# A change to a kernel

A Trainium2 kernel in raw Bass. Each change is traced through the code before it is run; then its result is given, and at the end why.

## The inputs

From the reference program:

~~~python
kernel_name = 'mk_dlrm_tower_d1_rec_r8_35d7d6'
~~~

The reference program's inputs, by name, type and shape:

~~~text
r_dense_t: float32 [512, 256]
ids: int32 [512, 26]
tbl_0: float32 [1000, 64]
tbl_1: float32 [1000, 64]
tbl_2: float32 [1000, 64]
tbl_3: float32 [1000, 64]
tbl_4: float32 [125000, 64]
tbl_5: float32 [1250, 64]
tbl_6: float32 [12500, 64]
tbl_7: float32 [12500, 64]
tbl_8: float32 [1250, 64]
tbl_9: float32 [1250, 64]
tbl_10: float32 [1000, 64]
tbl_11: float32 [125000, 64]
tbl_12: float32 [12500, 64]
tbl_13: float32 [1000, 64]
tbl_14: float32 [1250, 64]
tbl_15: float32 [1250, 64]
tbl_16: float32 [1250, 64]
tbl_17: float32 [125000, 64]
tbl_18: float32 [12500, 64]
tbl_19: float32 [1000, 64]
tbl_20: float32 [1250, 64]
tbl_21: float32 [1250, 64]
tbl_22: float32 [12500, 64]
tbl_23: float32 [1000, 64]
tbl_24: float32 [12500, 64]
tbl_25: float32 [12500, 64]
W_top1: float32 [768, 512]
b_top1: float32 [512]
W_top2: float32 [512, 256]
b_top2: float32 [256]
W_top3: float32 [256, 1]
L0_rec_Wd: float32 [128, 256]
L0_rec_gd: float32 [128]
L0_rec_bd: float32 [128]
L0_rec_Ws: float32 [128, 64]
L0_rec_gs: float32 [128]
L0_rec_bs: float32 [128]
L0_rec_Wsi: float32 [32, 26]
L0_rec_gsi: float32 [32]
L0_rec_bsi: float32 [32]
L0_rec_Wl: float32 [512, 528]
L0_rec_gl: float32 [512]
L0_rec_bl: float32 [512]
~~~

## The kernel

This version passes the check below. Parts that the changes do not touch are left out, as marked.

~~~python
from contextlib import ExitStack
import concourse.bass as bass
import numpy as np
from concourse import mybir
P = 128
BATCH, N_SPARSE, D_SPARSE, D_DENSE = 512, 26, 64, 256
E, PROJ, MAXD, DIMS_IN_USE = 128, 32, 512, 384
H1, H2 = 512, 256
EPS = 1e-5
QUARTERS = 4
QB = BATCH // QUARTERS
UNITS = 8
UB = QB // UNITS
TILES = QB * N_SPARSE // P
PERIOD = TILES // 2
BLOCK = 4
GROUPS = QB // BLOCK
BT = BLOCK * PROJ
BW = BT + BLOCK + 1
HALVES = 2
HB = UB // BLOCK // HALVES
KD = D_DENSE // P
KZ = DIMS_IN_USE // P
KTOP = KZ + KD
K1, K2 = H1 // P, H2 // P
XROWS = 2 * PROJ + 2
QT = P // PROJ
PAIR_TILES = PROJ // QT
RELAY = 2
def chunk_pairs():
    need = [-(-(UB * N_SPARSE * (u + 1)) // (2 * P)) for u in range(UNITS)]
    return [(a, b) for a, b in zip([0] + need[:-1], need)]
def segments():
    out, col = [], 0
    for u in range(UNITS // 2):
        segs = []
        lo, hi = UB * u, UB * (u + 1)
        for t in range(PERIOD):
            first = max(lo, t * P // N_SPARSE)
            last = min(hi - 1, (t * P + P - 1) // N_SPARSE)
            if first <= last:
                segs.append((t, first - lo, last - first + 1, col))
                col += (last - first + 1) * PROJ
        out.append(segs)
    return out, col
CHUNKS = chunk_pairs()
MIX, MIX_COLS = segments()
def pair_rows():
    return [(k % PROJ, QT * kt + k // PROJ) for kt in range(PAIR_TILES) for k in range(P)]
def tower(nc, tables, ids, bases, eye, ws, wmix, gs, bs, dense, wd, gd, bd, wl, wlx, gpq, bpq, fold, foldx, xscale,
          w1, b1, w2, b2, w3, gl, bl, out):
    f32, i32 = mybir.dt.float32, mybir.dt.int32
    ALU, ACT, AX = mybir.AluOpType, mybir.ActivationFunctionType, mybir.AxisListType
    ctx = ExitStack()
    with ctx:
        def sb(name, shape, dt=f32):
            return ctx.enter_context(nc.sbuf_tensor(name, shape, dt))
        def bank(name):
            return ctx.enter_context(nc.psum_tensor(name, [P, 512], f32))
        def sem(name):
            return ctx.enter_context(nc.semaphore(name))
# ... lines 62 to 74 left out
        mix_sb = sb("mix_sb", [P, MIX_COLS // PROJ, PROJ])
        mix_mean = sb("mix_mean", [P, MIX_COLS // PROJ])
        gs_sb = sb("gs_sb", [E, 1])
        bs_rep = sb("bs_rep", [N_SPARSE, E])
# ... lines 79 to 82 left out
        std2 = sb("std2", [E, 2, UB])
# ... lines 84 to 86 left out
        pairsT = sb("pairsT", [P, PAIR_TILES, QB])
        extraT = sb("extraT", [P, QB])
# ... lines 89 to 100 left out
        eps = sb("eps", [P, 1])
        wl_sb = sb("wl_sb", [P, PAIR_TILES, MAXD])
        wlx_sb = sb("wlx_sb", [PROJ, MAXD])
        wx = sb("wx", [XROWS, MAXD])
# ... lines 105 to 111 left out
        b1_sb = sb("b1_sb", [P, K1])
# ... lines 113 to 130 left out
        pZ = [bank("pZ0"), bank("pZ1")]
        pW = bank("pW")
        ids_in = sem("ids_in")
        ws_in = sem("ws_in")
        dense_in = sem("dense_in")
        mix_in = sem("mix_in")
        wl_in = sem("wl_in")
        top_in = sem("top_in")
        rows_ready = sem("rows_ready")
        consts_ready = sem("consts_ready")
        ws_steps = sem("ws_steps")
        mix_steps = sem("mix_steps")
        mix_ready = sem("mix_ready")
# ... lines 144 to 161 left out
        gathered = [sem(f"gathered{u}") for u in range(UNITS)]
# ... lines 163 to 178 left out
        cross_copied = sem("cross_copied")
        relaid = sem("relaid")
        linked = sem("linked")
# ... lines 182 to 188 left out
        top1_done = sem("top1_done")
# ... lines 190 to 192 left out
        top3_done = sem("top3_done")
        pW_free = sem("pW_free")
        y_out = sem("y_out")
        def after(eng, semaphore, value):
            if not (isinstance(value, int) and value <= 0):
                eng.wait_ge(semaphore, value)
        def quarters(eng, step, last_lag):
            for s in range(UNITS):
                step(0, s)
            with eng.Fori(1, QUARTERS) as i:
                for s in range(UNITS):
                    step(i, s)
            for s in range(last_lag + 1):
                step(QUARTERS, s)
        def unit(i, s, lag):
            q, u = (i, s - lag) if s >= lag else (i - 1, s - lag + UNITS)
            if isinstance(i, int) and (q < 0 or q >= QUARTERS):
                return None
            return q, u
        def quarter_step(i, s, at):
            return s == at and not (isinstance(i, int) and i == 0)
        LAG_Y, LAG_YN, LAG_A, LAG_Y2, LAG_T, LAG_Z = 1, 2, 2, 3, 4, 5
        SLOT_RELAY, SLOT_LINK, SLOT_TOP = (1, 4), 6, 7
        LINK_SPLIT = 5
        block = ctx.enter_context(nc.Block())
        @block.gpsimd
        def _(pool):
            pool.wait_ge(rows_ready, 1)
            for q in range(QUARTERS):
                for u in range(UNITS):
                    lo, hi = 2 * CHUNKS[u][0], 2 * CHUNKS[u][1]
                    after(pool, transposed, UNITS * (q - 1) + u + 1)
                    for t in range(lo, hi):
                        c = q * TILES + t
                        nc.gpsimd.indirect_dma_start(
                            emb[:, t, :], None, tables[:, :],
                            bass.IndirectOffsetOnAxis(rows_sb[:, c:c + 1], 0)).then_inc(gathered[u], 16)
        @block.sync
        def _(sp):
            sp.dma_start(ids_sb[:, :], ids).then_inc(ids_in, 16)
            sp.dma_start(bases_sb[:, :], bases).then_inc(ids_in, 16)
            sp.dma_start(ws_sb[:, :, :], ws).then_inc(ws_in, 16)
            sp.dma_start(eye_sb[:, :], eye).then_inc(ws_in, 16)
            sp.dma_start(mix_sb[:, :, :], wmix).then_inc(mix_in, 16)
            sp.dma_start(gs_sb[:, :], gs).then_inc(mix_in, 16)
            sp.dma_start(bs_rep[:, :], bs.broadcast_to([N_SPARSE, E])).then_inc(mix_in, 16)
            sp.dma_start(dense_sb[:, :, :], dense).then_inc(dense_in, 16)
            sp.dma_start(wd_sb[:, :, :], wd).then_inc(dense_in, 16)
            sp.dma_start(gd_sb[:, :], gd).then_inc(dense_in, 16)
            sp.dma_start(bd_sb[:, :], bd).then_inc(dense_in, 16)
            sp.dma_start(wl_sb[:, :, :], wl).then_inc(wl_in, 16)
            sp.dma_start(wlx_sb[:, :], wlx).then_inc(wl_in, 16)
            sp.dma_start(gpq_sb[:, :, :], gpq).then_inc(wl_in, 16)
            sp.dma_start(bpq_sb[:, :, :], bpq).then_inc(wl_in, 16)
            sp.dma_start(fold_sb[:, :, :], fold).then_inc(wl_in, 16)
            sp.dma_start(foldx_sb[:, :], foldx).then_inc(wl_in, 16)
            sp.dma_start(xscale_sb[:, :], xscale).then_inc(wl_in, 16)
            sp.dma_start(w1_sb[:, :, :], w1).then_inc(top_in, 16)
            sp.dma_start(b1_sb[:, :], b1).then_inc(top_in, 16)
            sp.dma_start(w2_sb[:, :, :], w2).then_inc(top_in, 16)
            sp.dma_start(b2_sb[:, :], b2).then_inc(top_in, 16)
            sp.dma_start(w3_sb[:, :], w3).then_inc(top_in, 16)
            sp.dma_start(gl_sb[:, :], gl).then_inc(top_in, 16)
            sp.dma_start(bl_sb[:, :], bl).then_inc(top_in, 16)
            sp.wait_ge(pW_free, QUARTERS + 1)
            sp.dma_start(out, y_all[:, :, :]).then_inc(y_out, 16)
            sp.wait_ge(y_out, 16)
        @block.tensor
        def _(pe):
            def project_x():
                pe.wait_ge(dense_in, 64)
                for t in range(QUARTERS):
                    for k in range(KD):
                        mm = nc.tensor.matmul(pW[:, E * t:E * (t + 1)], dense_sb[:, k, P * t:P * (t + 1)],
                                              wd_sb[:, k, :], start=k == 0, stop=k == KD - 1)
                mm.then_inc(x_projected, 1)
            def prepare_shift():
                pe.wait_ge(mix_ready, 1)
                nc.tensor.matmul(pZ[0][:, 0:PROJ], bs_rep[:, :], mix_sb[0:N_SPARSE, 0, :],
                                 start=True, stop=True).then_inc(shift_made, 1)
            def transpose_x():
                pe.wait_ge(x_normed, 1)
                for t in range(QUARTERS):
                    mm = nc.tensor.transpose(pZ[1][:, P * t:P * (t + 1)], xn[:, t, :], eye_sb[:, :])
                mm.then_inc(x_transposed, 1)
            def sum_x():
                pe.wait_ge(shift_ready, 1)
                pe.wait_ge(x_ready, 1)
                nc.tensor.matmul(pZ[0][0:1, :], ones[:, :], xT[:, :, :, :].rearrange("e q b g -> e (q b g)"),
                                 start=True, stop=True).then_inc(sx_made, 1)
            def prepare_link():
                pe.wait_ge(fold_ready, 1)
                for k in range(PAIR_TILES):
                    nc.tensor.matmul(pW[0:XROWS, :], fold_sb[:, k, :], wl_sb[:, k, :], start=k == 0, stop=False)
                nc.tensor.matmul(pW[0:XROWS, :], foldx_sb[:, :], wlx_sb[:, :],
                                 start=False, stop=True).then_inc(wx_made, 1)
            def prepare_top():
                pe.wait_ge(top_in, 112)
                pe.wait_ge(wx_ready, 1)
                for c in range(K1):
                    for k in range(KZ):
                        mm = nc.tensor.matmul(pW[:, c:c + 1], w1_sb[:, k, P * c:P * (c + 1)], bl_sb[:, k:k + 1],
                                              start=k == 0, stop=k == KZ - 1)
                mm.then_inc(bias1_made, 1)
            def stage_t(q, u):
                n = UNITS * q + u
                lo, hi = CHUNKS[u]
                pe.wait_ge(gathered[u], 32 * (hi - lo) * (q + 1))
                after(pe, embT_ready, n)
                for j in range(lo, hi):
                    mm = nc.tensor.transpose(pT[:, P * (j - lo):P * (j - lo + 1)],
                                             emb[:, 2 * j:2 * j + 2, :].rearrange("p t d -> p (t d)"), eye_sb[:, :])
                mm.then_inc(transposed, 1)
            def stage_y(q, u):
                n = UNITS * q + u
                lo, hi = CHUNKS[u]
                pe.wait_ge(embT_ready, n + 1)
                after(pe, yn_ready, n - 1)
                for j in range(hi - lo):
                    mm = nc.tensor.matmul(pY[u % 2][:, 2 * E * j:2 * E * (j + 1)], embT[:, u % 2, P * j:P * (j + 1)],
                                          ws_sb[:, :, :].rearrange("p t e -> p (t e)"), start=True, stop=True)
                mm.then_inc(projected, 1)
            def stage_a(q, u):
                n = UNITS * q + u
                pe.wait_ge(yn_ready, n + 1)
                if isinstance(q, int) and q == 0 and u < len(MIX):
                    pe.wait_ge(mix_ready, u + 1)
                after(pe, y2_ready, n - 1)
                segs = MIX[u % len(MIX)]
                for t, first, count, col in segs:
                    tile = PERIOD * (u // len(MIX)) + t
                    mm = nc.tensor.matmul(
                        pA[u % 2][:, PROJ * first:PROJ * (first + count)], yn[:, tile, :],
                        mix_sb[:, col // PROJ:col // PROJ + count, :].rearrange("p b c -> p (b c)"),
                        start=t == segs[0][0], stop=t == segs[-1][0], skip_group_check=True)
                mm.then_inc(mixed, 1)
            def stage_z(q, u):
                n = UNITS * q + u
                pe.wait_ge(t_ready, n + 1)
                pe.wait_ge(x_placed, n + 1)
                if isinstance(q, int) and n == 0:
                    pe.wait_ge(sx_ready, 1)
                for h in range(HALVES):
                    after(pe, cross_copied, HALVES * (n - 1) + h + 1)
                    for j in range(HB):
                        block_tx = tx[:, u % 2, HB * h + j]
                        mm = nc.tensor.matmul(pZ[h][:, BW * j:BW * (j + 1)], block_tx[:, 0:BT],
                                              block_tx, start=True, stop=True)
                    mm.then_inc(cross_done, 1)
            def link_first(q):
                pe.wait_ge(relaid, RELAY * (q + 1) + 1)
                pe.wait_ge(pW_free, q + 1)
                for k in range(LINK_SPLIT):
                    nc.tensor.matmul(pW[:, :], pairsT[:, k, :], wl_sb[:, k, :], start=k == 0, stop=False)
            def link_rest(q):
                for k in range(LINK_SPLIT, PAIR_TILES):
                    nc.tensor.matmul(pW[:, :], pairsT[:, k, :], wl_sb[:, k, :], start=False, stop=False)
                nc.tensor.matmul(pW[:, :], extraT[0:XROWS, :], wx[:, :], start=False, stop=True).then_inc(linked, 1)
            def transpose_z(q):
                pe.wait_ge(z_ready, q + 1)
                for k in range(KZ):
                    mm = nc.tensor.transpose(pW[:, P * k:P * (k + 1)], zn[:, P * k:P * (k + 1)], eye_sb[:, :])
                mm.then_inc(z_transposed, 1)
            def top1(q):
                pe.wait_ge(hz_ready, q + 1)
                for c in range(K1):
                    for k in range(KTOP):
                        rhs = hz[:, k, :] if k < KZ else dense_sb[:, k - KZ, bass.ts(q, QB)]
                        mm = nc.tensor.matmul(pW[:, QB * c:QB * (c + 1)], w1_sb[:, k, P * c:P * (c + 1)], rhs,
                                              start=k == 0, stop=k == KTOP - 1)
                mm.then_inc(top1_done, 1)
            def top2(q):
                pe.wait_ge(h1_ready, q + 1)
                for c in range(K2):
                    for k in range(K1):
                        mm = nc.tensor.matmul(pW[:, QB * c:QB * (c + 1)], w2_sb[:, k, P * c:P * (c + 1)], h1[:, k, :],
                                              start=k == 0, stop=k == K1 - 1)
                mm.then_inc(top2_done, 1)
            def top3(q):
                pe.wait_ge(h2_ready, q + 1)
                for k in range(K2):
                    mm = nc.tensor.matmul(pW[0:1, 0:QB], w3_sb[:, k:k + 1], h2[:, k, :],
                                          start=k == 0, stop=k == K2 - 1)
                mm.then_inc(top3_done, 1)
            def step(i, s):
                if quarter_step(i, s, SLOT_TOP):
                    transpose_z(i - 1)
                if (at := unit(i, s, LAG_Z)):
                    stage_z(*at)
                if (at := unit(i, s, 0)):
                    stage_t(*at)
                if isinstance(i, int) and i == 0:
                    if s == 1:
                        pe.wait_ge(ws_steps, 3)
                if quarter_step(i, s, SLOT_TOP):
                    top1(i - 1)
                if quarter_step(i, s, SLOT_LINK):
                    link_rest(i - 1)
                if (at := unit(i, s, LAG_Y)):
                    stage_y(*at)
                if isinstance(i, int) and i == 0:
                    if s == 0:
                        project_x()
                    if s == 1:
                        prepare_shift()
                    if s == 2:
                        transpose_x()
                    if s == 3:
                        sum_x()
                if (at := unit(i, s, LAG_A)):
                    stage_a(*at)
                if isinstance(i, int) and i == 0:
                    if s == 5:
                        prepare_link()
                    if s == 6:
                        prepare_top()
                if quarter_step(i, s, SLOT_TOP):
                    top2(i - 1)
                    top3(i - 1)
                if quarter_step(i, s, SLOT_LINK - 1):
                    link_first(i - 1)
            pe.wait_ge(ws_in, 32)
            quarters(pe, step, UNITS - 1)
        @block.scalar
        def _(act):
            def root_x():
                act.wait_ge(x_stats, 2 * QUARTERS)
                act.activation(xstd[:, :], xmv[:, :, 1], ACT.Sqrt, bias=eps[:, :]).then_inc(x_std, 1)
            def make_sx():
                act.wait_ge(sx_made, 1)
                act.activation(sx[:, :], pZ[0][0:1, :], ACT.Copy).then_inc(sx_ready, 1)
            def copy_embT(q, u):
                n = UNITS * q + u
                w = P * (CHUNKS[u][1] - CHUNKS[u][0])
                act.wait_ge(transposed, n + 1)
                after(act, projected, n - 1)
                act.activation(embT[:, u % 2, 0:w], pT[:, 0:w], ACT.Copy).then_inc(embT_ready, 1)
            def square1(q, u):
                n = UNITS * q + u
                w = 2 * (CHUNKS[u][1] - CHUNKS[u][0])
                act.wait_ge(projected, n + 1)
                after(act, std1_ready, n - 1)
                for t in range(w):
                    a = act.activation(sq1[:, u % 2, t, :], pY[u % 2][:, E * t:E * (t + 1)], ACT.Square, accum_out=ss1[:, u % 2, t:t + 1])
                a.then_inc(summed1, 1)
            def root1(q, u):
                n = UNITS * q + u
                w = 2 * (CHUNKS[u][1] - CHUNKS[u][0])
                act.wait_ge(summed1, n + 1)
                after(act, rstd1_ready, n - 1)
                act.activation(std1[:, u % 2, 0:w], ss1[:, u % 2, 0:w], ACT.Sqrt, bias=eps[:, :],
                               scale=1.0 / E).then_inc(std1_ready, 1)
            def square2(q, u):
                n = UNITS * q + u
                act.wait_ge(y2_ready, n + 1)
                after(act, summed2, n - 1)
                act.activation(sq2[:, u % 2], y2[:, u % 2], ACT.Square).then_inc(squared2, 1)
            def root2(q, u):
                n = UNITS * q + u
                act.wait_ge(summed2, n + 1)
                after(act, rstd2_ready, n - 1)
                act.activation(std2[:, u % 2], ss2[:, u % 2], ACT.Sqrt, bias=eps[:, :],
                               scale=1.0 / PROJ).then_inc(std2_ready, 1)
            def copy_cross(q, u):
                n = UNITS * q + u
                for h in range(HALVES):
                    act.wait_ge(cross_done, HALVES * n + h + 1)
                    if u % (UNITS // RELAY) == 0 and h == 0:
                        after(act, relaid, RELAY * (q - 1) + u // (UNITS // RELAY) + 2)
                    g = (UB // BLOCK) * u + HB * h
                    act.activation(crossed[:, :, g:g + HB].rearrange("p c g -> p g c"),
                                   pZ[h][:, 0:HB * BW].rearrange("p (g c) -> p g c", c=BW),
                                   ACT.Copy).then_inc(cross_copied, 1)
            def root_link(q):
                act.wait_ge(link_mean, q + 1)
                act.activation(wstd[:, :], wmv[:, 1:2], ACT.Sqrt, bias=eps[:, :]).then_inc(link_std, 1)
            def copy_hz(q):
                act.wait_ge(z_transposed, q + 1)
                act.activation(hz[:, :, :], pW[:, 0:KZ * QB].rearrange("p (k b) -> p k b", b=QB),
                               ACT.Copy).then_inc(hz_ready, 1)
            def relu1(q):
                act.wait_ge(top1_done, q + 1)
                act.wait_ge(pW_free, 1)
                for c in range(K1):
                    a = act.activation(h1[:, c, :], pW[:, QB * c:QB * (c + 1)], ACT.Relu, bias=bias1[:, c:c + 1])
                a.then_inc(h1_ready, 1)
            def relu2(q):
                act.wait_ge(top2_done, q + 1)
                for c in range(K2):
                    a = act.activation(h2[:, c, :], pW[:, QB * c:QB * (c + 1)], ACT.Relu, bias=b2_sb[:, c:c + 1])
                a.then_inc(h2_ready, 1)
            def step(i, s):
                if quarter_step(i, s, SLOT_TOP):
                    copy_hz(i - 1)
                if (at := unit(i, s, LAG_Y)):
                    copy_embT(*at)
                if (at := unit(i, s, LAG_Y2)):
                    square2(*at)
                if (at := unit(i, s, LAG_Z)):
                    copy_cross(*at)
                if quarter_step(i, s, SLOT_TOP):
                    relu1(i - 1)
                if (at := unit(i, s, LAG_Y)):
                    square1(*at)
                    root1(*at)
                if isinstance(i, int) and i == 0:
                    if s == 1:
                        root_x()
                    if s == 4:
                        make_sx()
                if quarter_step(i, s, SLOT_TOP):
                    relu2(i - 1)
                if quarter_step(i, s, SLOT_LINK):
                    root_link(i - 1)
                if (at := unit(i, s, LAG_Y2)):
                    root2(*at)
            act.wait_ge(consts_ready, 1)
            quarters(act, step, UNITS - 1)
        @block.vector
        def _(dve):
            V = nc.vector
            def prepare():
                V.memset(ones[:, :], 1.0)
                V.memset(tx[:, :, :, BW - 1:BW], 1.0)
                V.memset(extraT[2 * PROJ:3 * PROJ, :], 1.0).then_inc(relaid, 1)
                V.memset(eps[:, :], EPS).then_inc(consts_ready, 1)
                dve.wait_ge(ids_in, 32)
                V.tensor_tensor(rows_sb[:, :], ids_sb[:, :], bases_sb[:, :], ALU.add).then_inc(rows_ready, 1)
                dve.wait_ge(ws_in, 32)
                V.tensor_reduce(ws_mean[:, :], ws_sb[:, :, :], AX.X, ALU.add).then_inc(ws_steps, 1)
                dve.wait_ge(ws_steps, 1)
                V.tensor_scalar(ws_mean[:, :], ws_mean[:, :], 1.0 / E, None, ALU.mult).then_inc(ws_steps, 1)
                dve.wait_ge(ws_steps, 2)
                V.tensor_tensor(ws_sb[:, :, :], ws_sb[:, :, :], ws_mean[:, :, None].broadcast_to([P, 2, E]),
                                ALU.subtract).then_inc(ws_steps, 1)
            def centre_mix(u):
                first = MIX[u][0][3] // PROJ
                last = (MIX[u + 1][0][3] if u + 1 < len(MIX) else MIX_COLS) // PROJ
                part, mean = mix_sb[:, first:last, :], mix_mean[:, first:last]
                dve.wait_ge(mix_in, 48)
                V.tensor_reduce(mean, part, AX.X, ALU.add).then_inc(mix_steps, 1)
                dve.wait_ge(mix_steps, 2 * u + 1)
                V.tensor_scalar(mean, mean, 1.0 / PROJ, None, ALU.mult).then_inc(mix_steps, 1)
                dve.wait_ge(mix_steps, 2 * u + 2)
                V.tensor_tensor(part, part, mean[:, :, None].broadcast_to([P, last - first, PROJ]),
                                ALU.subtract).then_inc(mix_ready, 1)
            def stats_x():
                dve.wait_ge(x_projected, 1)
                for t in range(QUARTERS):
                    V.bn_stats(xstat[:, t, :], pW[:, E * t:E * (t + 1)]).then_inc(x_stats, 1)
                dve.wait_ge(x_stats, QUARTERS)
                for t in range(QUARTERS):
                    V.bn_aggr(xmv[:, t, :], xstat[:, t, :]).then_inc(x_stats, 1)
            def norm_x():
                dve.wait_ge(x_std, 1)
                V.reciprocal(xrstd[:, :], xstd[:, :]).then_inc(x_rstd, 1)
                dve.wait_ge(x_rstd, 1)
                for t in range(QUARTERS):
                    v = V.tensor_scalar(xn[:, t, :], pW[:, E * t:E * (t + 1)], xmv[:, t, 0:1], xrstd[:, t:t + 1],
                                        ALU.subtract, ALU.mult)
                v.then_inc(x_normed, 1)
            def affine_x():
                dve.wait_ge(x_transposed, 1)
                V.tensor_scalar(xT[:, :, :, :].rearrange("e q b g -> e (q b g)"), pZ[1][:, :], gd_sb[:, :],
                                bd_sb[:, :], ALU.mult, ALU.add).then_inc(x_ready, 1)
            def make_shift():
                dve.wait_ge(shift_made, 1)
                V.tensor_copy(shift[:, :], pZ[0][:, 0:PROJ]).then_inc(shift_ready, 1)
            def fold_link():
                dve.wait_ge(wl_in, 112)
                V.tensor_tensor(gg[:, :], gpq_sb[:, 0, :], gpq_sb[:, 1, :], ALU.mult).then_inc(gg_ready, 1)
                V.scalar_tensor_tensor(fold_sb[:, :, XROWS - 1], bpq_sb[:, 0, :], float(E), bpq_sb[:, 1, :],
                                       ALU.mult, ALU.mult).then_inc(fold_ready, 1)
            def scale_link():
                dve.wait_ge(wx_made, 1)
                V.tensor_scalar(wx[:, :], pW[0:XROWS, :], xscale_sb[:, :], None, ALU.mult).then_inc(wx_ready, 1)
            def scale_wl(tiles):
                dve.wait_ge(gg_ready, 1)
                for k in tiles:
                    V.tensor_scalar(wl_sb[:, k, :], wl_sb[:, k, :], gg[:, k:k + 1], None,
                                    ALU.mult).then_inc(wl_ready, 1)
            def scale_top():
                dve.wait_ge(bias1_made, 1)
                dve.wait_ge(top_in, 112)
                V.tensor_tensor(bias1[:, :], pW[:, 0:K1], b1_sb[:, :], ALU.add).then_inc(pW_free, 1)
                for k in range(KZ):
                    V.tensor_scalar(w1_sb[:, k, :], w1_sb[:, k, :], gl_sb[:, k:k + 1], None,
                                    ALU.mult).then_inc(w1_ready, 1)
            def invert1(q, u):
                n = UNITS * q + u
                w = 2 * (CHUNKS[u][1] - CHUNKS[u][0])
                dve.wait_ge(std1_ready, n + 1)
                after(dve, yn_ready, n - 1)
                V.reciprocal(rstd1[:, u % 2, 0:w], std1[:, u % 2, 0:w]).then_inc(rstd1_ready, 1)
            def norm1(q, u):
                n = UNITS * q + u
                lo, hi = 2 * CHUNKS[u][0], 2 * CHUNKS[u][1]
                w = hi - lo
                dve.wait_ge(rstd1_ready, n + 1)
                after(dve, mixed, n - UNITS + 2)
                V.tensor_tensor(yn[:, lo:hi, :], pY[u % 2][:, 0:w * E].rearrange("p (t e) -> p t e", e=E),
                                rstd1[:, u % 2, 0:w, None].broadcast_to([P, w, E]), ALU.mult).then_inc(yn_ready, 1)
            def affine2(q, u):
                n = UNITS * q + u
                dve.wait_ge(mixed, n + 1)
                after(dve, squared2, n - 1)
                after(dve, t_ready, n - 1)
                V.scalar_tensor_tensor(y2[:, u % 2], pA[u % 2][:, :].rearrange("e (b c) -> e b c", c=PROJ),
                                       gs_sb[:, :], shift[:, None, :].broadcast_to([E, UB, PROJ]),
                                       ALU.mult, ALU.add).then_inc(y2_ready, 1)
            def sum2(q, u):
                n = UNITS * q + u
                dve.wait_ge(squared2, n + 1)
                after(dve, std2_ready, n - 1)
                V.tensor_reduce(ss2[:, u % 2], sq2[:, u % 2], AX.X, ALU.add).then_inc(summed2, 1)
            def invert2(q, u):
                n = UNITS * q + u
                dve.wait_ge(std2_ready, n + 1)
                after(dve, t_ready, n - 1)
                V.reciprocal(rstd2[:, u % 2], std2[:, u % 2]).then_inc(rstd2_ready, 1)
            def place_x(q, u):
                n = UNITS * q + u
                after(dve, cross_done, HALVES * (n - 1))
                g = (UB // BLOCK) * u
                V.tensor_copy(tx[:, u % 2, :, BT:BT + BLOCK],
                              xT[:, q, :, g:g + UB // BLOCK].rearrange("e b g -> e g b")
                              if isinstance(q, int) else
                              xT[:, bass.ds(q, 1), :, g:g + UB // BLOCK].rearrange("e o b g -> e (o g) b")
                              ).then_inc(x_placed, 1)
            def norm2(q, u):
                n = UNITS * q + u
                dve.wait_ge(rstd2_ready, n + 1)
                V.tensor_tensor(tx[:, u % 2, :, 0:BT].rearrange("e g (b c) -> e g b c", b=BLOCK),
                                y2[:, u % 2].rearrange("e (g b) c -> e g b c", b=BLOCK),
                                rstd2[:, u % 2].rearrange("e (g b) -> e g b", b=BLOCK)[:, :, :, None]
                                .broadcast_to([E, UB // BLOCK, BLOCK, PROJ]), ALU.mult).then_inc(t_ready, 1)
            def relay(q, part):
                width = GROUPS // RELAY
                groups = slice(width * part, width * (part + 1))
                dve.wait_ge(cross_copied, HALVES * (UNITS * q + UNITS // RELAY * (part + 1)))
                for b4 in range(BLOCK):
                    rows, at = slice(PROJ * b4, PROJ * (b4 + 1)), GROUPS * b4 + width * part
                    for j in range(QT):
                        V.tensor_copy(pairsT[PROJ * j:PROJ * (j + 1), :, at:at + width],
                                      crossed[rows, PROJ * b4 + j:PROJ * (b4 + 1):QT, groups])
                    V.tensor_copy(extraT[0:PROJ, at:at + width], crossed[rows, BT + b4, groups])
                    last = V.tensor_copy(extraT[PROJ:2 * PROJ, at:at + width], crossed[rows, BW - 1, groups])
                if part == RELAY - 1:
                    last = V.tensor_copy(extraT[2 * PROJ:2 * PROJ + 1, :],
                                         sx[0:1, QB * q:QB * (q + 1)] if isinstance(q, int) else sx[0:1, bass.ts(q, QB)])
                last.then_inc(relaid, 1)
            def link_norm(q):
                dve.wait_ge(linked, q + 1)
                V.bn_stats(wstat[:, :], pW[:, :]).then_inc(link_stats, 1)
                dve.wait_ge(consts_ready, 1)
                dve.wait_ge(link_stats, q + 1)
                V.bn_aggr(wmv[:, :], wstat[:, :]).then_inc(link_mean, 1)
                dve.wait_ge(link_std, q + 1)
                V.reciprocal(wrstd[:, :], wstd[:, :]).then_inc(link_rstd, 1)
                dve.wait_ge(link_rstd, q + 1)
                V.tensor_scalar(zn[:, :], pW[:, 0:DIMS_IN_USE], wmv[:, 0:1], wrstd[:, :],
                                ALU.subtract, ALU.mult).then_inc(z_ready, 1)
            def copy_y(q):
                dve.wait_ge(top3_done, q + 1)
                y_q = y_all[:, q, :] if isinstance(q, int) else y_all[:, bass.ds(q, 1), :].rearrange("o q b -> o (q b)")
                V.tensor_scalar(y_q, pW[0:1, 0:QB], 1.0, None, ALU.mult).then_inc(pW_free, 1)
            def step(i, s):
                first = isinstance(i, int) and i == 0
                if first and s == 1:
                    stats_x()
                if first and s == 2:
                    norm_x()
                    make_shift()
                if first and s == 3:
                    affine_x()
                if first and s == 5:
                    fold_link()
                if first and s == 6:
                    scale_link()
                    scale_wl(range(0, PAIR_TILES // 2))
                if first and s == 7:
                    scale_top()
                    scale_wl(range(PAIR_TILES // 2, PAIR_TILES))
                if (at := unit(i, s, LAG_Y2)):
                    affine2(*at)
                if (at := unit(i, s, LAG_YN)):
                    invert1(*at)
                    norm1(*at)
                if (at := unit(i, s, LAG_T)):
                    invert2(*at)
                    place_x(*at)
                    norm2(*at)
                if quarter_step(i, s, SLOT_LINK):
                    link_norm(i - 1)
                if (at := unit(i, s, LAG_Y2)):
                    sum2(*at)
                if first and s < len(MIX) - 1:
                    centre_mix(s + 1)
                for part in range(RELAY):
                    if quarter_step(i, s, SLOT_RELAY[part]):
                        relay(i - 1, part)
                if quarter_step(i, s, SLOT_TOP):
                    copy_y(i - 1)
            prepare()
            centre_mix(0)
            quarters(dve, step, UNITS - 1)
def kernel(**inputs):
    import concourse.bacc as bacc
    from concourse.bass_utils import run_bass_kernel_spmd
    a = {name: np.asarray(value) for name, value in inputs.items()}
# ... lines 703 to 705 left out
    bases = np.tile(starts, BATCH).reshape(QUARTERS * TILES, P).T
# ... lines 707 to 709 left out
    wmix = np.zeros((P, MIX_COLS // PROJ, PROJ), f32)
    for u, segs in enumerate(MIX):
        for t, first, count, col in segs:
# ... lines 713 to 719 left out
    wl = np.zeros((PAIR_TILES * P, MAXD), f32)
# ... lines 721 to 735 left out
    def k_tiles(w):
        return w.reshape(-1, P, *w.shape[1:]).swapaxes(0, 1)
# ... lines 738 to 744 left out
        "b1": k_tiles(a["b_top1"]), "w2": k_tiles(a["W_top2"]), "b2": k_tiles(a["b_top2"]),
# ... lines 746 to 750 left out
    args = [nc.dram_tensor(k, v.shape, mybir.dt.from_np(v.dtype), kind="ExternalInput").ap() for k, v in arrays.items()]
    out = nc.dram_tensor("out_y", (1, QUARTERS, QB), mybir.dt.float32, kind="ExternalOutput").ap()
# ... lines 753 to 757 left out
~~~

## The check

Each version is built for the chip and then run in the instruction-level simulator with its race detector on. The run must end, and the outputs must be finite and agree with the reference within bounds. A version can fail by a data race, a semaphore race, a deadlock, NaN or inf, wrong values, a read of memory that it has not written, or a refusal by the build. The simulator fills memory that was never written with NaN and refuses most reads of bytes that still belong to an earlier tile.

## Change 1, to the kernel above

~~~diff
--- before.py
+++ after.py
@@ -45,6 +45,8 @@
     return out, col
 CHUNKS = chunk_pairs()
 MIX, MIX_COLS = segments()
+def mix_part(u):
+    return MIX[u][0][3] // PROJ, (MIX[u + 1][0][3] if u + 1 < len(MIX) else MIX_COLS) // PROJ
 def pair_rows():
     return [(k % PROJ, QT * kt + k // PROJ) for kt in range(PAIR_TILES) for k in range(P)]
 def tower(nc, tables, ids, bases, eye, ws, wmix, gs, bs, dense, wd, gd, bd, wl, wlx, gpq, bpq, fold, foldx, xscale,
@@ -133,7 +135,8 @@
         ids_in = sem("ids_in")
         ws_in = sem("ws_in")
         dense_in = sem("dense_in")
-        mix_in = sem("mix_in")
+        mix_in = [sem(f"mix_in{u}") for u in range(len(MIX))]
+        gsbs_in = sem("gsbs_in")
         wl_in = sem("wl_in")
         top_in = sem("top_in")
         rows_ready = sem("rows_ready")
@@ -196,24 +199,33 @@
         def after(eng, semaphore, value):
             if not (isinstance(value, int) and value <= 0):
                 eng.wait_ge(semaphore, value)
-        def quarters(eng, step, last_lag):
-            for s in range(UNITS):
-                step(0, s)
-            with eng.Fori(1, QUARTERS) as i:
+        def run_rounds(eng, step):
+            for i in (0, 1):
                 for s in range(UNITS):
                     step(i, s)
-            for s in range(last_lag + 1):
-                step(QUARTERS, s)
+            with eng.Fori(2, QUARTERS) as i:
+                for s in range(UNITS):
+                    step(i, s)
+            for i in (QUARTERS, QUARTERS + 1):
+                for s in range(UNITS):
+                    step(i, s)
         def unit(i, s, lag):
             q, u = (i, s - lag) if s >= lag else (i - 1, s - lag + UNITS)
             if isinstance(i, int) and (q < 0 or q >= QUARTERS):
                 return None
             return q, u
-        def quarter_step(i, s, at):
-            return s == at and not (isinstance(i, int) and i == 0)
+        def quarter(i, s, when):
+            if s != when[1] or isinstance(i, int) and not 0 <= i - when[0] < QUARTERS:
+                return None
+            return (i - when[0],)
         LAG_Y, LAG_YN, LAG_A, LAG_Y2, LAG_T, LAG_Z = 1, 2, 2, 3, 4, 5
-        SLOT_RELAY, SLOT_LINK, SLOT_TOP = (1, 4), 6, 7
-        LINK_SPLIT = 5
+        RELAYS = [((1, 2), 0, (0, 1)), ((1, 3), 0, (2, 3)), ((1, 5), 1, (0, 1)), ((1, 6), 1, (2, 3))]
+        LINKS = [((1, 7), 0, 3), ((2, 0), 3, 6), ((2, 1), 6, PAIR_TILES + 1)]
+        LINKED = LINKS[-1][0]
+        TRANSPOSE = (2, 2)
+        TOP1 = [((2, 3), 0, K1 // 2), ((2, 4), K1 // 2, K1)]
+        TOP2 = (2, 5)
+        TOP3 = (2, 6)
         block = ctx.enter_context(nc.Block())
         @block.gpsimd
         def _(pool):
@@ -233,22 +245,35 @@
             sp.dma_start(bases_sb[:, :], bases).then_inc(ids_in, 16)
             sp.dma_start(ws_sb[:, :, :], ws).then_inc(ws_in, 16)
             sp.dma_start(eye_sb[:, :], eye).then_inc(ws_in, 16)
-            sp.dma_start(mix_sb[:, :, :], wmix).then_inc(mix_in, 16)
-            sp.dma_start(gs_sb[:, :], gs).then_inc(mix_in, 16)
-            sp.dma_start(bs_rep[:, :], bs.broadcast_to([N_SPARSE, E])).then_inc(mix_in, 16)
+            def load_mix(u):
+                lo, hi = mix_part(u)
+                sp.dma_start(mix_sb[:, lo:hi, :], wmix[:, lo:hi, :]).then_inc(mix_in[u], 16)
+            load_mix(0)
+            sp.dma_start(gs_sb[:, :], gs).then_inc(gsbs_in, 16)
+            sp.dma_start(bs_rep[:, :], bs.broadcast_to([N_SPARSE, E])).then_inc(gsbs_in, 16)
+            sp.wait_ge(gathered[0], 16 * 4)
+            load_mix(1)
             sp.dma_start(dense_sb[:, :, :], dense).then_inc(dense_in, 16)
             sp.dma_start(wd_sb[:, :, :], wd).then_inc(dense_in, 16)
             sp.dma_start(gd_sb[:, :], gd).then_inc(dense_in, 16)
             sp.dma_start(bd_sb[:, :], bd).then_inc(dense_in, 16)
-            sp.dma_start(wl_sb[:, :, :], wl).then_inc(wl_in, 16)
+            sp.wait_ge(gathered[1], 16 * 4)
+            load_mix(2)
+            load_mix(3)
+            sp.wait_ge(gathered[2], 16 * 2)
+            for k in range(0, PAIR_TILES, 2):
+                sp.dma_start(wl_sb[:, k:k + 2, :], wl[:, k:k + 2, :]).then_inc(wl_in, 16)
+                sp.wait_ge(wl_in, 8 * (k + 2))
             sp.dma_start(wlx_sb[:, :], wlx).then_inc(wl_in, 16)
             sp.dma_start(gpq_sb[:, :, :], gpq).then_inc(wl_in, 16)
             sp.dma_start(bpq_sb[:, :, :], bpq).then_inc(wl_in, 16)
             sp.dma_start(fold_sb[:, :, :], fold).then_inc(wl_in, 16)
             sp.dma_start(foldx_sb[:, :], foldx).then_inc(wl_in, 16)
             sp.dma_start(xscale_sb[:, :], xscale).then_inc(wl_in, 16)
+            sp.wait_ge(gathered[4], 16 * 4)
+            sp.dma_start(b1_sb[:, :], b1).then_inc(top_in, 16)
             sp.dma_start(w1_sb[:, :, :], w1).then_inc(top_in, 16)
-            sp.dma_start(b1_sb[:, :], b1).then_inc(top_in, 16)
+            sp.wait_ge(gathered[5], 16 * 2)
             sp.dma_start(w2_sb[:, :, :], w2).then_inc(top_in, 16)
             sp.dma_start(b2_sb[:, :], b2).then_inc(top_in, 16)
             sp.dma_start(w3_sb[:, :], w3).then_inc(top_in, 16)
@@ -268,6 +293,7 @@
                 mm.then_inc(x_projected, 1)
             def prepare_shift():
                 pe.wait_ge(mix_ready, 1)
+                pe.wait_ge(gsbs_in, 32)
                 nc.tensor.matmul(pZ[0][:, 0:PROJ], bs_rep[:, :], mix_sb[0:N_SPARSE, 0, :],
                                  start=True, stop=True).then_inc(shift_made, 1)
             def transpose_x():
@@ -339,28 +365,29 @@
                         mm = nc.tensor.matmul(pZ[h][:, BW * j:BW * (j + 1)], block_tx[:, 0:BT],
                                               block_tx, start=True, stop=True)
                     mm.then_inc(cross_done, 1)
-            def link_first(q):
-                pe.wait_ge(relaid, RELAY * (q + 1) + 1)
-                pe.wait_ge(pW_free, q + 1)
-                for k in range(LINK_SPLIT):
+            def link(q, lo, hi):
+                if lo == 0:
+                    pe.wait_ge(relaid, RELAY * (q + 1) + 1)
+                    pe.wait_ge(pW_free, q + 1)
+                for k in range(lo, min(hi, PAIR_TILES)):
                     nc.tensor.matmul(pW[:, :], pairsT[:, k, :], wl_sb[:, k, :], start=k == 0, stop=False)
-            def link_rest(q):
-                for k in range(LINK_SPLIT, PAIR_TILES):
-                    nc.tensor.matmul(pW[:, :], pairsT[:, k, :], wl_sb[:, k, :], start=False, stop=False)
-                nc.tensor.matmul(pW[:, :], extraT[0:XROWS, :], wx[:, :], start=False, stop=True).then_inc(linked, 1)
+                if hi > PAIR_TILES:
+                    nc.tensor.matmul(pW[:, :], extraT[0:XROWS, :], wx[:, :],
+                                     start=False, stop=True).then_inc(linked, 1)
             def transpose_z(q):
                 pe.wait_ge(z_ready, q + 1)
                 for k in range(KZ):
                     mm = nc.tensor.transpose(pW[:, P * k:P * (k + 1)], zn[:, P * k:P * (k + 1)], eye_sb[:, :])
                 mm.then_inc(z_transposed, 1)
-            def top1(q):
+            def top1(q, lo, hi):
                 pe.wait_ge(hz_ready, q + 1)
-                for c in range(K1):
+                for c in range(lo, hi):
                     for k in range(KTOP):
                         rhs = hz[:, k, :] if k < KZ else dense_sb[:, k - KZ, bass.ts(q, QB)]
                         mm = nc.tensor.matmul(pW[:, QB * c:QB * (c + 1)], w1_sb[:, k, P * c:P * (c + 1)], rhs,
                                               start=k == 0, stop=k == KTOP - 1)
-                mm.then_inc(top1_done, 1)
+                if hi == K1:
+                    mm.then_inc(top1_done, 1)
             def top2(q):
                 pe.wait_ge(h1_ready, q + 1)
                 for c in range(K2):
@@ -375,44 +402,42 @@
                                           start=k == 0, stop=k == K2 - 1)
                 mm.then_inc(top3_done, 1)
             def step(i, s):
-                if quarter_step(i, s, SLOT_TOP):
-                    transpose_z(i - 1)
+                first = isinstance(i, int) and i == 0
                 if (at := unit(i, s, LAG_Z)):
                     stage_z(*at)
                 if (at := unit(i, s, 0)):
                     stage_t(*at)
-                if isinstance(i, int) and i == 0:
-                    if s == 1:
-                        pe.wait_ge(ws_steps, 3)
-                if quarter_step(i, s, SLOT_TOP):
-                    top1(i - 1)
-                if quarter_step(i, s, SLOT_LINK):
-                    link_rest(i - 1)
+                if first and s == 1:
+                    pe.wait_ge(ws_steps, 3)
                 if (at := unit(i, s, LAG_Y)):
                     stage_y(*at)
-                if isinstance(i, int) and i == 0:
-                    if s == 0:
-                        project_x()
-                    if s == 1:
-                        prepare_shift()
-                    if s == 2:
-                        transpose_x()
-                    if s == 3:
-                        sum_x()
+                if (at := quarter(i, s, TRANSPOSE)):
+                    transpose_z(*at)
+                for when, lo, hi in LINKS:
+                    if (at := quarter(i, s, when)):
+                        link(*at, lo, hi)
+                for when, lo, hi in TOP1:
+                    if (at := quarter(i, s, when)):
+                        top1(*at, lo, hi)
+                if (at := quarter(i, s, TOP2)):
+                    top2(*at)
+                if (at := quarter(i, s, TOP3)):
+                    top3(*at)
+                if first and s == 1:
+                    project_x()
+                    prepare_shift()
+                if first and s == 2:
+                    transpose_x()
+                if first and s == 3:
+                    sum_x()
                 if (at := unit(i, s, LAG_A)):
                     stage_a(*at)
-                if isinstance(i, int) and i == 0:
-                    if s == 5:
-                        prepare_link()
-                    if s == 6:
-                        prepare_top()
-                if quarter_step(i, s, SLOT_TOP):
-                    top2(i - 1)
-                    top3(i - 1)
-                if quarter_step(i, s, SLOT_LINK - 1):
-                    link_first(i - 1)
+                if first and s == 6:
+                    prepare_link()
+                if first and s == 7:
+                    prepare_top()
             pe.wait_ge(ws_in, 32)
-            quarters(pe, step, UNITS - 1)
+            run_rounds(pe, step)
         @block.scalar
         def _(act):
             def root_x():
@@ -482,32 +507,33 @@
                     a = act.activation(h2[:, c, :], pW[:, QB * c:QB * (c + 1)], ACT.Relu, bias=b2_sb[:, c:c + 1])
                 a.then_inc(h2_ready, 1)
             def step(i, s):
-                if quarter_step(i, s, SLOT_TOP):
-                    copy_hz(i - 1)
+                first = isinstance(i, int) and i == 0
                 if (at := unit(i, s, LAG_Y)):
                     copy_embT(*at)
                 if (at := unit(i, s, LAG_Y2)):
                     square2(*at)
                 if (at := unit(i, s, LAG_Z)):
                     copy_cross(*at)
-                if quarter_step(i, s, SLOT_TOP):
-                    relu1(i - 1)
                 if (at := unit(i, s, LAG_Y)):
                     square1(*at)
                     root1(*at)
-                if isinstance(i, int) and i == 0:
-                    if s == 1:
-                        root_x()
-                    if s == 4:
-                        make_sx()
-                if quarter_step(i, s, SLOT_TOP):
-                    relu2(i - 1)
-                if quarter_step(i, s, SLOT_LINK):
-                    root_link(i - 1)
+                if first and s == 2:
+                    root_x()
+                if first and s == 4:
+                    make_sx()
+                if (at := quarter(i, s, LINKED)):
+                    root_link(*at)
+                if (at := quarter(i, s, TRANSPOSE)):
+                    copy_hz(*at)
+                if (at := quarter(i, s, TOP1[-1][0])):
+                    relu1(*at)
+                if (at := quarter(i, s, TOP2)):
+                    relu2(*at)
                 if (at := unit(i, s, LAG_Y2)):
                     root2(*at)
             act.wait_ge(consts_ready, 1)
-            quarters(act, step, UNITS - 1)
+            act.activation(std2[:, 0, 0:1], eps[:, :], ACT.Sqrt)
+            run_rounds(act, step)
         @block.vector
         def _(dve):
             V = nc.vector
@@ -526,10 +552,9 @@
                 V.tensor_tensor(ws_sb[:, :, :], ws_sb[:, :, :], ws_mean[:, :, None].broadcast_to([P, 2, E]),
                                 ALU.subtract).then_inc(ws_steps, 1)
             def centre_mix(u):
-                first = MIX[u][0][3] // PROJ
-                last = (MIX[u + 1][0][3] if u + 1 < len(MIX) else MIX_COLS) // PROJ
+                first, last = mix_part(u)
                 part, mean = mix_sb[:, first:last, :], mix_mean[:, first:last]
-                dve.wait_ge(mix_in, 48)
+                dve.wait_ge(mix_in[u], 16)
                 V.tensor_reduce(mean, part, AX.X, ALU.add).then_inc(mix_steps, 1)
                 dve.wait_ge(mix_steps, 2 * u + 1)
                 V.tensor_scalar(mean, mean, 1.0 / PROJ, None, ALU.mult).then_inc(mix_steps, 1)
@@ -557,9 +582,10 @@
                                 bd_sb[:, :], ALU.mult, ALU.add).then_inc(x_ready, 1)
             def make_shift():
                 dve.wait_ge(shift_made, 1)
+                dve.wait_ge(gsbs_in, 32)
                 V.tensor_copy(shift[:, :], pZ[0][:, 0:PROJ]).then_inc(shift_ready, 1)
             def fold_link():
-                dve.wait_ge(wl_in, 112)
+                dve.wait_ge(wl_in, 16 * (PAIR_TILES // 2 + 6))
                 V.tensor_tensor(gg[:, :], gpq_sb[:, 0, :], gpq_sb[:, 1, :], ALU.mult).then_inc(gg_ready, 1)
                 V.scalar_tensor_tensor(fold_sb[:, :, XROWS - 1], bpq_sb[:, 0, :], float(E), bpq_sb[:, 1, :],
                                        ALU.mult, ALU.mult).then_inc(fold_ready, 1)
@@ -626,21 +652,22 @@
                                 y2[:, u % 2].rearrange("e (g b) c -> e g b c", b=BLOCK),
                                 rstd2[:, u % 2].rearrange("e (g b) -> e g b", b=BLOCK)[:, :, :, None]
                                 .broadcast_to([E, UB // BLOCK, BLOCK, PROJ]), ALU.mult).then_inc(t_ready, 1)
-            def relay(q, part):
+            def relay(q, part, samples):
                 width = GROUPS // RELAY
                 groups = slice(width * part, width * (part + 1))
                 dve.wait_ge(cross_copied, HALVES * (UNITS * q + UNITS // RELAY * (part + 1)))
-                for b4 in range(BLOCK):
+                for b4 in samples:
                     rows, at = slice(PROJ * b4, PROJ * (b4 + 1)), GROUPS * b4 + width * part
                     for j in range(QT):
                         V.tensor_copy(pairsT[PROJ * j:PROJ * (j + 1), :, at:at + width],
                                       crossed[rows, PROJ * b4 + j:PROJ * (b4 + 1):QT, groups])
                     V.tensor_copy(extraT[0:PROJ, at:at + width], crossed[rows, BT + b4, groups])
                     last = V.tensor_copy(extraT[PROJ:2 * PROJ, at:at + width], crossed[rows, BW - 1, groups])
-                if part == RELAY - 1:
+                if part == RELAY - 1 and BLOCK - 1 in samples:
                     last = V.tensor_copy(extraT[2 * PROJ:2 * PROJ + 1, :],
                                          sx[0:1, QB * q:QB * (q + 1)] if isinstance(q, int) else sx[0:1, bass.ts(q, QB)])
-                last.then_inc(relaid, 1)
+                if BLOCK - 1 in samples:
+                    last.then_inc(relaid, 1)
             def link_norm(q):
                 dve.wait_ge(linked, q + 1)
                 V.bn_stats(wstat[:, :], pW[:, :]).then_inc(link_stats, 1)
@@ -658,21 +685,21 @@
                 V.tensor_scalar(y_q, pW[0:1, 0:QB], 1.0, None, ALU.mult).then_inc(pW_free, 1)
             def step(i, s):
                 first = isinstance(i, int) and i == 0
-                if first and s == 1:
+                if first and s == 2:
                     stats_x()
-                if first and s == 2:
-                    norm_x()
                     make_shift()
                 if first and s == 3:
+                    norm_x()
+                if first and s == 4:
                     affine_x()
-                if first and s == 5:
+                if first and s == 6:
                     fold_link()
-                if first and s == 6:
+                if first and s == 7:
                     scale_link()
-                    scale_wl(range(0, PAIR_TILES // 2))
-                if first and s == 7:
+                if isinstance(i, int) and i == 1 and s == 0:
                     scale_top()
-                    scale_wl(range(PAIR_TILES // 2, PAIR_TILES))
+                if isinstance(i, int) and i == 1 and s < PAIR_TILES // 2:
+                    scale_wl(range(2 * s, 2 * s + 2))
                 if (at := unit(i, s, LAG_Y2)):
                     affine2(*at)
                 if (at := unit(i, s, LAG_YN)):
@@ -682,20 +709,20 @@
                     invert2(*at)
                     place_x(*at)
                     norm2(*at)
-                if quarter_step(i, s, SLOT_LINK):
-                    link_norm(i - 1)
                 if (at := unit(i, s, LAG_Y2)):
                     sum2(*at)
                 if first and s < len(MIX) - 1:
                     centre_mix(s + 1)
-                for part in range(RELAY):
-                    if quarter_step(i, s, SLOT_RELAY[part]):
-                        relay(i - 1, part)
-                if quarter_step(i, s, SLOT_TOP):
-                    copy_y(i - 1)
+                for when, part, samples in RELAYS:
+                    if (at := quarter(i, s, when)):
+                        relay(*at, part, samples)
+                if (at := quarter(i, s, LINKED)):
+                    link_norm(*at)
+                if (at := quarter(i, s, TOP3)):
+                    copy_y(*at)
             prepare()
             centre_mix(0)
-            quarters(dve, step, UNITS - 1)
+            run_rounds(dve, step)
 def kernel(**inputs):
     import concourse.bacc as bacc
     from concourse.bass_utils import run_bass_kernel_spmd
~~~

### Trace

1. Hunks in order, no judgement.
 - `mix_part(u)` is added, with the bounds `centre_mix` used to compute.
 - `mix_in` becomes four semaphores; `gsbs_in` is new.
 - `quarters` becomes `run_rounds`: rounds 0, 1 static, `Fori(2, 4)`, rounds 4, 5 static. `quarter` replaces `quarter_step`; slot tables RELAYS, LINKS, TRANSPOSE, TOP1, TOP2, TOP3.
 - SP: mix_sb in four loads, waits on `gathered[u]`, wl_sb in four loads with waits on `wl_in`, b1 before w1.
 - PE: `prepare_shift` waits `gsbs_in`; `link` in three pieces, `top1` in two; set-up moves to later steps.
 - ACT: tail work moves; one extra Sqrt into std2.
 - DVE: `mix_in[u]`, `gsbs_in` and `wl_in` waits; relay by samples; set-up and tail move.

2. Constants. Pairs needed are ceil(416(u+1)/256) = 2, 4, 5, 7, 9, 10, 12, 13, so tiles per unit are 4, 4, 2, 4, 4, 2, 4, 2. In quarter 0 `gathered[0]` reaches 64, `[1]` 64, `[2]` 32, `[4]` 64, `[5]` 32. SP waits 16*4, 16*4, 16*2, 16*4, 16*2: each is exactly the full first-quarter count. Could quarter 1 increments help meet one? The pool issues them after `transposed`, which PE raises only after its own wait for 64 (or 32). They cannot.

3. Can SP block for ever? Quarter-0 gathers wait only on `rows_ready`, raised in `prepare()` before `centre_mix(0)` and needing `ids_in` only. DVE step 0 waits on `mix_in[1]`, which follows `gathered[0]`. No edge returns to DVE, so this closes.

4. Load counts. PAIR_TILES = 8. The wl loop issues k = 0, 2, 4, 6 and waits 16, 32, 48, 64. Six more loads give 160; `fold_link` waits 16*(4+6) = 160. `top_in` has b1, w1, w2, b2, w3, gl, bl = 112, as waited. `gsbs_in` has two = 32. `mix_in[u]` has one = 16. No reader of these loads on PE or DVE waits for an intermediate DMA count to stand in for one particular load.

5. Who orders gs_sb before `affine2`? `make_shift` at step 2 has `dve.wait_ge(gsbs_in, 32)`, and `affine2(0,0)` is at step 3. bs_rep is read after PE's own wait. gd_sb and bd_sb: `project_x` waits 64, and `affine_x` follows x_transposed. mix_sb slot 0 is covered by `mix_ready` 1.

6. Round 0 set-up as a chain. PE step 1: stage_y(0,0), project_x, prepare_shift. DVE step 2: stats_x, make_shift, norm1(0,0). ACT step 2: square1(0,1) needs projected 2, which PE step 2 gives before `transpose_x`; then root_x. PE waits in transpose_x for x_normed, raised by DVE step 3 norm_x. Does DVE need PE's stage_a(0,0) first? norm_x stands before affine2(0,0) in step 3, so no. Then stage_a(0,0) gives mixed 1.

7. PE step 3: `sum_x` waits x_ready, from DVE step 4 `affine_x`. DVE must finish step 3: affine2(0,0) wants mixed 1 (PE step 2), norm1(0,1) wants ACT step 2, sum2(0,0) wants squared2 1, which ACT step 3 issues before square1. All are available. affine_x precedes affine2(0,1), whose mixed 2 comes after sum_x. ACT step 4 make_sx then feeds stage_z(0,0) at PE step 5. No cycle.

8. xT is now written at step 4 and read by place_x(0,0) in the same step. The Trainium skill says DRAIN alone does not make a same-engine read-after-write safe. Is there a real wait? affine2(0,1) waits mixed 2; PE's stage_a(0,1) follows sum_x, with `pe.wait_ge(x_ready, 1)`. The read is ordered. For shift, affine2(0,0) waits mixed 1; stage_a(0,0) waits yn_ready 1 and stands behind transpose_x's wait for x_normed, both raised by DVE instructions behind make_shift on its strict FIFO.

9. pZ and pW in set-up. pZ[0]: make_shift's read precedes sum_x by `shift_ready`; make_sx precedes stage_z by `sx_ready`. pZ[1]: affine_x precedes t_ready. pW: norm_x precedes prepare_link through fold_ready; scale_link precedes prepare_top through wx_ready; scale_top at (1,0) raises pW_free to 1 before link(0) at (1,7). PE step 7 prepare_top waits DVE step 7 scale_link, which waits only PE step 6. This closes too.

10. scale_wl runs at rounds (1,0)..(1,3), tiles 0-1 through 6-7. prepare_link's read of raw wl_sb ended before `wx_made`, waited by scale_link. link(0) waits relaid 3, raised at (1,6) behind those writes. w1_sb is scaled after bias1_made and first used by top1 at round 2.

11. Rounds by value. i=0: quarter gives None for both offsets. i=1: relay(0), link(0) first piece. i=2: offsets give 1 and 0; i=3: 2 and 1. i=4: relay(3), link(3) at step 7, tail of 2. i=5: link(3) at steps 0, 1, tail of 3. copy_y(3) makes pW_free 5, as SP waits. Units at i=5 give q=4 or 5, hence None.

12. Relay and crossed. Unit 3 of q is copied at (q+1,0), part 0 runs at steps 2, 3; unit 7 at step 4, part 1 at steps 5, 6. relaid becomes 2q+2 and 2q+3, once per part because of `if BLOCK - 1 in samples`. copy_cross(q+1,0) at (q+1,5) waits 2q+2; unit 4 at (q+2,1) waits 2q+3. Both increments belong to earlier DVE steps.

13. Are pairsT and extraT overwritten under link(q)? Its last piece is at (q+2,1). DVE runs link_norm(q) there, waiting `linked` q+1, and relay(q+1) begins only at (q+2,2). Ordered.

14. pW over the long link. link(q) opens at (q+1,7) after pW_free q+1, raised by copy_y(q-1) at (q+1,6). Pieces 0-2, 3-5, 6-7 plus extraT share one start and one stop; interleaved stages write pZ, pT, pY, pA, other banks, so their starts leave pW's bits alone. top1 halves write columns 0-255 and 256-511, each c a complete group, with no pW reader between. transpose_z waits z_ready, copy_hz z_transposed, relu1 top1_done.

15. Tail cycles. At step 1 ACT's root_link waits DVE's link_mean. DVE reaches it after sum2, needing squared2, issued earlier in that ACT step; root2 comes after root_link but DVE needs it only next step. At steps 4, 5, 6, top1, relu1, top2, relu2, top3 and copy_y proceed forward only.

16. Added Sqrt: eps [P,1] to std2[:, 0, 0:1], SBUF to SBUF, fp32, after consts_ready. It has no increment. root2(0,0) later overwrites that element after waiting summed2, which depends on squared2, from behind the Sqrt on ACT's FIFO. No earlier reader of std2 exists. sqrt(1e-5) is finite.

17. Left-out lines hold the wmix and wl arrays, but slicing `wmix[:, lo:hi, :]` and `wl[:, k:k+2, :]` fits the shapes that the former whole copies needed. Nothing found fails. The riskiest new access is place_x reading xT in the step that writes it, closed by `pe.wait_ge(x_ready, 1)` ahead of stage_a(0,1) and the wait for mixed 2. The forecast is a pass.

Verdict before the run: it passes the check (chance of passing: 86 in 100).

### Result

The version passed the check.

## Why change 1 passed

A near version failed with a data race:

~~~text
RaceCondition: Single-core race (core 0)
WRITE(pairsT) without proper synchronization with prior op READ(pairsT) which is PE instruction #212, but this WRITE is only synchronized with PE instructions through #203.
Prior Instruction I-855 :  PE Matmult out=[dt.float32@pW_set:[[512, 128], [1, 512]]] in=[dt.float32@wl_sb_set+3072:[[4096, 128], [1, 512]], dt.float32@pairsT_set+768:[[1024, 128], [1, 128]]] start_tensor_calc=False stop_tensor_calc=False tile_size=(128, 128) tile_position=(0, 0) 
Current Instruction I-2361 : DVE TensorCopy wait:S[cross_copied]>=R[DVE_tmp_2345] out=[dt.float32@pairsT_set:[[1024, 32], [128, 8], [1, 16]]] in=[dt.float32@crossed_set:[[4256, 32], [128, 8], [1, 16]]] 
~~~

From that version to this one:

~~~diff
--- before.py
+++ after.py
@@ -220,5 +220,5 @@
             return (i - when[0],)
         LAG_Y, LAG_YN, LAG_A, LAG_Y2, LAG_T, LAG_Z = 1, 2, 2, 3, 4, 5
-        RELAYS = [((1, 1), 0, (0, 1)), ((1, 2), 0, (2, 3)), ((1, 5), 1, (0, 1)), ((1, 6), 1, (2, 3))]
+        RELAYS = [((1, 2), 0, (0, 1)), ((1, 3), 0, (2, 3)), ((1, 5), 1, (0, 1)), ((1, 6), 1, (2, 3))]
         LINKS = [((1, 7), 0, 3), ((2, 0), 3, 6), ((2, 1), 6, PAIR_TILES + 1)]
         LINKED = LINKS[-1][0]
~~~

The riskiest place is the reuse of pairsT and extraT, now that `link(q)` runs in three pieces, the last at (q+2,1). The next quarter's first relay part waits only on `cross_copied`, and the count it waits for does not cover the last piece's link matmuls. What protects the buffers is DVE's own order: at (q+2,1) `link_norm` executes `dve.wait_ge(linked, q + 1)`, and `linked` is raised by the last link matmul. RELAYS starts with `((1, 2), 0, (0, 1))`, so relay(q+1) begins at (q+2,2), behind that wait.

The near version had `((1, 1), 0, (0, 1))`. That relay falls in the same step as the last piece, and in DVE's `step` the relay loop stands before `link_norm`. The message fits exactly. The prior read is at pairsT+768 and wl_sb+3072, which is k = 6 (6*128 and 6*512), the first matmul of the piece `6, PAIR_TILES + 1`. The write is a DVE TensorCopy of 32 partitions by 8 pair tiles by 16 groups, waiting on `cross_copied` and synchronised with PE only through #203, short of #212.

The deciding rule comes from the message and the code: a write needs a wait that covers the earlier reader on another engine. The simulator pass does not test the chip.

The trace in hindsight. The forecast was right. Step 13 decided it: `linked` is waited in `link_norm` at (q+2,1), and relay(q+1) begins only at (q+2,2). The near run confirms that one step earlier is a race. Step 12's counts also hold: 2q+2 and 2q+3 are raised at (q+1,3) and (q+1,6), before the copies that wait for them at (q+1,5) and (q+2,1). The last step named place_x as the riskiest access, while the margin the near run exposes is the relay slot. Step 17 leaned on left-out array lines; the pass settles that the sliced loads of wmix and wl build and give right values.

To carry over. When a consumer's matmuls are split over later steps of a software pipeline, find the next writer of their input buffer and check that, in its engine's program order, it stands behind a wait that covers the last piece, even within the same step.
